# A change to a kernel

A Trainium2 kernel in raw Bass. Each change is traced through the code before it is run; then its result is given, and at the end why.

## The kernel

This version passes the check below. Parts that the changes do not touch are left out, as marked.

~~~python
from contextlib import ExitStack
import math
import concourse.bass as bass
from concourse import mybir
F32 = mybir.dt.float32
F32R = mybir.dt.float32r
I32 = mybir.dt.int32
U32 = mybir.dt.uint32
U8 = mybir.dt.uint8
ALU = mybir.AluOpType
ACT = mybir.ActivationFunctionType
AX_X = mybir.AxisListType.X
P = 128
BANK = 512
# ... lines 15 to 18 left out
def resid_stack_kernel(nc, x, lengths, languages, labels, codebook, log_dt, C_ri, log_A_real, A_imag, D_skip,
                       W1, Wr, A_lang, B_lang, W2, A_lab, B_lab, W3, scale_log, A3_lora, B3_lora, out):
    B, H, L = x.shape
    N = A_imag.shape[1]
    NC = L // P
    E, R, _ = A_lang.shape
    ER = E * R
    NL, _, RL = A_lab.shape
# ... lines 27 to 29 left out
    HB = 2
    TILES = H // HB
    SPAN = 32
    LOWC = ER + E + LR
    C_H, C_LOG, C_LOW = L, L + ER, L + ER + E
    MW = L + LOWC
    EW = L + ER
# ... lines 37 to 39 left out
    assert (B, N, ER, LR, HB * B, L // SPAN) == (64, 64, 128, 160, P, SPAN)
# ... lines 41 to 50 left out
    QO = L // QUARTERS
    QT_TILES = QO // P
    QCOLS = QT_TILES * L
# ... lines 54 to 56 left out
    mask = place("mask", [P, NC, B], I32)
# ... lines 58 to 60 left out
    Mh = place("Mh", [P, NC, MW], F32R)
    Ml = place("Ml", [P, NC, MW], F32R)
    R1h = place("R1h", [P, L], F32R)
    R1l = place("R1l", [P, L], F32R)
    R2s = place("R2s", [3 * RL, L], F32R)
# ... lines 66 to 79 left out
    vq = place("vq", [P, QT_TILES, L], F32)
    dq = [place(f"dq{n}", [P, QT_TILES, L], F32) for n in range(2)]
    step_t = place("step_t", [P, 2, 1024], F32)
    qq = [place(f"quant{q}", [P, QT_TILES, L], F32) for q in range(QUARTERS)]
# ... lines 84 to 97 left out
    A2 = place("A2", [P, NC, L], F32)
    LA = place("LA", [P, NC, NL, RL], F32)
    W2s = place("W2s", [P, 2, L], F32)
    B3s = place("B3s", [2 * R3, L], F32R)
    A3hh = place("A3hh", [2 * R3, L], F32R)
    A3lo = place("A3lo", [2 * R3, L], F32R)
# ... lines 104 to 111 left out
    A3raw = place("A3raw", [R3, L], F32, at=region_q + 4 * (6 * QCOLS + 2 * 1024))
    HH = H // 2
    C_U, C_W, C_CHUNK = slice(SPAN, SPAN + PARTS), slice(SPAN + PARTS, SPAN + 2 * PARTS), SPAN + 2 * PARTS
# ... lines 115 to 121 left out
    coef = place("coef", [P, TILES, 2, 3], F32)
# ... lines 123 to 129 left out
    A_nat = place("A_nat", [P, L], F32, at=region_carry + 4 * 2 * EW)
    Wr_nat = place("Wr_nat", [E, L], F32)
    BwIn = place("BwIn", [P, NC, RL], F32)
    len_i = place("len_i", [P, B], I32)
    len_f = place("len_f", [P, B], F32)
    ids_i = place("ids_i", [P, 2], I32)
    ids_f = place("ids_f", [P, 2], F32)
    lidx = place("lidx", [P, NC, B], F32)
# ... lines 138 to 153 left out
    CB = NC * B
    SB = CB - B
# ... lines 156 to 168 left out
    ZZ = place("ZZ", [P, NC - 1, 2, B], F32, at=at_expo)
# ... lines 170 to 175 left out
    xh, xl, Sl_strip, x0h, x0l = (strips_r[:, :, n * P:(n + 1) * P] for n in (1, 2, 4, 5, 6))
    SL_ROWS = NC // HB
    Sl = Sl_strip[:, :, 0:SB // SL_ROWS]
    O = place("O", [P, L], F32, at=region_lowrank)
# ... lines 180 to 186 left out
    lowTs = place("lowTs", [3 * RL, P], F32R)
    assert cursor[0] <= region_lowrank + 4 * NC * QO, (cursor[0], region_lowrank)
    with ExitStack() as ctx:
        bank = [ctx.enter_context(nc.psum_tensor(f"bank{n}", [P, BANK], F32)) for n in range(8)]
        def sem(name):
            return ctx.enter_context(nc.semaphore(name))
        ld_kgen, ld_codes, ld_ids, ld_d = sem("ld_kgen"), sem("ld_codes"), sem("ld_ids"), sem("ld_d")
        ld_b3, ld_a3, ld_rank, ld_blang, ld_la = sem("ld_b3"), sem("ld_a3"), sem("ld_rank"), sem("ld_blang"), sem("ld_la")
        ld_w1, ld_scale = [sem(f"ld_w1_block{it}") for it in range(NC)], sem("ld_scale")
        ld_c = sem("ld_c")
        ld_w2, ld_w3 = [sem("ld_w2a"), sem("ld_w2b")], [sem(f"ld_w3_tile{t}") for t in range(QT_TILES)]
        kpad_stored = sem("kpad_stored")
        ident_ready, consts_ready, pool_step, bw_ready, e1_ready, a2_ready = (
            sem("ident_ready"), sem("consts_ready"), sem("pool_step"), sem("bw_ready"), sem("e1_ready"), sem("a2_ready"))
        dve_step, act_step, stage_full, stage_free = sem("dve_step"), sem("act_step"), sem("stage_full"), sem("stage_free")
        places_ready, sel_ready, early_done = sem("places_ready"), sem("sel_ready"), sem("early_done")
        nat_rem, nat_sin, nat4_ready = sem("nat_rem"), sem("nat_sin"), sem("nat4_ready")
        tab_rem, tab_sin, tab_pow, tab_out = sem("tab_rem"), sem("tab_sin"), sem("tab_pow"), sem("tab_out")
        exp_ready, exp_done, cols_ready, a3_pad = sem("exp_ready"), sem("exp_done"), sem("cols_ready"), sem("a3_pad")
        kern_full, kern_taken, kernT_full = sem("kern_full"), sem("kern_taken"), sem("kernT_full")
        kf_ready, kh_ready, kl_ready = sem("kf_ready"), sem("kh_ready"), sem("kl_ready")
        b3t_full, b3_hi, b3_lo, qt_main, qt_taken = sem("b3t_full"), sem("b3_hi"), sem("b3_lo"), sem("qt_main"), sem("qt_taken")
        quant_init, quant_done, v_used = sem("quant_init"), sem("quant_done"), sem("v_used")
        v_ready, above_done = sem("v_ready"), sem("above_done")
        qt_full, qt_free, a3_ready = sem("qt_full"), sem("qt_free"), sem("a3_ready")
        m_full, m_taken, m_lo, lowrank_hi, lowrank_lo = sem("m_full"), sem("m_taken"), sem("m_lo"), sem("lowrank_hi"), sem("lowrank_lo")
        passed = {e: sem(f"waits_passed_{e}") for e in ("dve", "pool")}
        def hold(eng, name):
            eng.sem_inc(passed[name], 1)
# ... lines 216 to 239 left out
        mno = {j: n for n, j in enumerate(j for j in order if j[0] == "m")}
        LAST_Q = QUARTERS - 1
        M_LAST = mno["m", LAST_Q, 0]
        KERN_IN = 6
        def m_bank(n):
            return bank[2 + n % 6 if n < M_LAST else 4 + n % 4]
        def m_before(n):
            return max([k + 1 for k in range(n) if m_bank(k) is m_bank(n)], default=0)
        def stage(j):
            return bank[jobno[j] % 2]
        def m_parts(q, mt):
            cols = slice(q * QO, (q + 1) * QO)
            if mt == MT:
                return slice(0, 3 * RL), R2s[:, cols], None
            if mt == NC:
                return slice(0, P), R1h[:, cols], R1l[:, cols]
# ... lines 256 to 261 stand in the diff
                for k in range(PARTS):
                    nc.sync.dma_start(t[k * SPAN:(k + 1) * SPAN, bh, :, :],
                                      bass.AP(x.tensor, bh * SPAN * H * L + HB * i * L + k * SPAN,
                                              [[H * L, SPAN], [P, HB * NC], [1, SPAN]])).then_inc(loaded, 16)
        def load_toep(i):
            for k in range(PARTS):
                src = bass.AP(kpad.tensor, HB * i * 2 * KP + P - SPAN * k - SPAN + 1, [[1, SPAN], [KP, 2 * HB], [1, P]])
                nc.sync.dma_start(toep[k * SPAN:(k + 1) * SPAN, :, :, :].rearrange("p h t m -> p (h t) m").bitcast(F32),
                                  src).then_inc(toep_loaded, 16)
        xq_done, xT_done, xh_done, xl_done = sem("xq_done"), sem("xT_done"), sem("xh_done"), sem("xl_done")
        qb_step, qc_step, bT_done, bh_done, bl_done = sem("qb_step"), sem("qc_step"), sem("bT_done"), sem("bh_done"), sem("bl_done")
        ch_done, cl_done, z_done, z_out = sem("ch_done"), sem("cl_done"), sem("z_done"), sem("z_out")
        scan_step, sk_done, sh_done, sl_done = sem("scan_step"), sem("sk_done"), sem("sh_done"), sem("sl_done")
        t0_done = sem("t0_done")
        conv_done, x0_done, x0h_done, x0l_done = sem("conv_done"), sem("x0_done"), sem("x0h_done"), sem("x0l_done")
        lr_done, gap_done, gexp_done, hg_done = sem("lr_done"), sem("gap_done"), sem("gexp_done"), sem("hg_done")
        hgT_ready, hgTh_done, hgTl_done = sem("hgT_ready"), sem("hgTh_done"), sem("hgTl_done")
        low_done, low3_done, lowT_ready, lowTh_done, lowTl_done = (
            sem("low_done"), sem("low3_done"), sem("lowT_ready"), sem("lowTh_done"), sem("lowTl_done"))
# ... lines 281 to 286 stand in the diff
        with nc.Block() as block:
            @block.sync
            def _(sp):
                def store(i):
                    for hh in range(HB):
                        sp.dma_start(bass.AP(out.tensor, (HB * i + hh) * L, [[H * L, B], [1, L]]),
                                     O[hh * B:(hh + 1) * B, :]).then_inc(out_stored, 16)
                def load_q(i):
                    sp.wait_ge(xq_done, HB * i)
                    load_x(i, X, x_loaded)
                def load_T(i):
                    sp.wait_ge(xT_done, HB * i)
                    load_x(i, XT, xt_loaded)
                def load_within(i):
                    sp.wait_ge(t0_done, HB * i)
                    load_toep(i)
                def load_w2(ot):
                    sp.dma_start(W2s[:, ot % 2, :], W2[ot * P:(ot + 1) * P, :]).then_inc(ld_w2[ot % 2], 16)
                def load_w3(q, t):
                    sp.dma_start(vq[:, t, :], W3[q * QO + t * P:q * QO + (t + 1) * P, :]).then_inc(ld_w3[t], 16)
                sp.dma_start(cb[:, :], bass.AP(codebook.tensor, 0, [[0, P], [1, K_CODES]])).then_inc(ld_codes, 16)
                sp.dma_start(scale8[:, :], scale_log.rearrange("(t p) g a -> t (p g a)", p=P)).then_inc(ld_scale, 16)
                for it in range(NC):
                    sp.dma_start(E1[:, it, 0:L], W1[it * P:(it + 1) * P, :]).then_inc(ld_w1[it], 16)
                load_w2(1)
                sp.dma_start(B3n[:, :, :], B3_lora.rearrange("(t p) r -> p t r", p=P)).then_inc(ld_b3, 16)
                sp.dma_start(A3raw[:, :], A3_lora).then_inc(ld_a3, 16)
                for t in range(QT_TILES):
                    load_w3(0, t)
                def next_w2(ot):
                    sp.wait_ge(stage_full, jobno[("w2t", ot - 2, 1)] + 1)
                    load_w2(ot)
                next_w2(2)
                for it in range(NC):
                    sp.dma_start(E1[:, it, L:EW].rearrange("p (e r) -> p e r", e=E),
                                 B_lang[:, it * P:(it + 1) * P, :].rearrange("e o r -> o e r")).then_inc(ld_blang, 16)
                sp.dma_start(A_nat[:, :], A_lang.rearrange("e r d -> (e r) d")).then_inc(ld_rank, 16)
                sp.dma_start(Wr_nat[:, :], Wr).then_inc(ld_rank, 16)
                sp.dma_start(BwIn[:, :, :], B_lab.rearrange("(t p) r -> p t r", p=P)).then_inc(ld_rank, 16)
                next_w2(3)
                sp.wait_ge(consts_ready, 1)
                sp.dma_start(kpad[:, :, 0:P], zpad[:, :, :]).then_inc(kpad_stored, 16)
                sp.dma_start(Drow[:, :], D_skip.rearrange("(a h) -> a h", a=1)).then_inc(ld_d, 16)
                for it in range(NC):
                    sp.dma_start(LA[:, it, :, :], A_lab[:, it * P:(it + 1) * P, :].rearrange("l i r -> i l r")).then_inc(ld_la, 16)
                def next_w3(q):
                    for t in range(QT_TILES):
                        sp.wait_ge(v_used, QT_TILES * (q - 1) + t + 1)
# ... lines 335 to 341 left out
                sp.wait_ge(stage_full, jobno["a3", 2, 3] + 1)
# ... lines 343 to 345 left out
                load_T(1)
                for part, t, ready in ((0, Kh, kh_ready), (1, Kl, kl_ready)):
                    sp.wait_ge(ready, 1)
                    sp.dma_start(bass.AP(kpad.tensor, part * KP + P, [[2 * KP, H], [1, P]]), t[:, :].bitcast(F32)).then_inc(kpad_stored, 16)
                sp.wait_ge(kpad_stored, 48)
                load_toep(0)
                load_q(2)
                load_within(1)
                load_within(2)
                for i in range(TILES):
                    if i > 0:
                        sp.wait_ge(out_taken, 2 * i + 1)
                        store(i - 1)
                    if i + 3 < TILES:
                        load_q(i + 3)
                    if i + 2 < TILES:
# ... lines 362 to 370 stand in the diff
                to_B, to_C = slice(PARTS, 2 * PARTS), slice(0, PARTS)
                def expand_b(i, first=False):
                    if not first:
                        pool.wait_ge(bT_done, i)
                        pool.wait_ge(qb_step, Q_STEPS * i)
                        hold(pool, "pool")
                    heads = bass.ds(HB * i, HB)
                    for dst, x, e in ((QB, X1T, pow_r), (Q2, X2T, pow_i)):
                        pool.tensor_tensor(dst[:, :, :, :], x[:, heads, to_B].unsqueeze(3).broadcast_to(shape),
                                           e[:, heads, 0:SPAN].unsqueeze(2).broadcast_to(shape), ALU.mult).then_inc(qb_step, 1)
                    pool.wait_ge(qb_step, Q_STEPS * i + 2)
                    pool.tensor_tensor(QB[:, :, :, :], QB[:, :, :, :], Q2[:, :, :, :], ALU.add).then_inc(qb_step, 1)
                def expand_c(i, b_before):
                    if i is not None:
                        pool.wait_ge(ch_done, i)
                        pool.wait_ge(cl_done, i)
                    pool.wait_ge(qb_step, b_before)
                    hold(pool, "pool")
                    i = 0 if i is None else i
                    heads = bass.ds(HB * i, HB)
# ... lines 391 to 416 left out
                pool.iota(lidx[:, :, :], pattern=[[P, NC], [0, B]], base=0, channel_multiplier=1,
# ... lines 418 to 482 left out
                pool.tensor_scalar(E1[:, :, L:EW], E1[:, :, L:EW], 2.0, None, ALU.mult).then_inc(e1_ready, 1)
# ... lines 484 to 488 left out
                for j in order:
                    name, *which = j
                    if j == ("lap", MT - 1):
                        pool.wait_ge(lowrank_hi, 3)
                        pool.tensor_tensor(Ml[:, :, C_H:C_LOW], AT[:, :, :], Mh[:, :, C_H:C_LOW].bitcast(F32), ALU.subtract).then_inc(lowrank_lo, 1)
                        pool.tensor_tensor(Ml[:, :, C_LOW:MW], LAp[:, 0:NC, :], Mh[:, :, C_LOW:MW].bitcast(F32), ALU.subtract).then_inc(lowrank_lo, 1)
# ... lines 495 to 501 left out
                    elif name == "m":
# ... lines 503 to 506 left out
                        if mt == MT:
                            rows = slice(2 * RL, 3 * RL)
# ... lines 509 to 531 left out
                with pool.Fori(0, LAST - 2) as i:
# ... lines 533 to 535 left out
                for i in (LAST - 2, LAST - 1):
                    expand_c(i + 1, Q_STEPS * TILES)
                    c_lo(i + 1)
            @block.tensor
            def _(pe):
# ... lines 541 to 547 left out
                def chunk_states(i, hh, first=False):
# ... lines 549 to 553 left out
                    for n, (w, p) in enumerate(PARTS3):
                        last = pe.matmul(psZ[hh][:, 0:SB].rearrange("p (c b) -> p c b", b=B), (Bh, Bl)[w][:, hh, :],
                                         (xh, xl)[p][:, 0:NC - 1, hh * B:(hh + 1) * B], start=(n == 0), stop=(n == 2))
                    last.then_inc(z_done, 1)
                def within(i, hh, first=False):
# ... lines 559 to 562 left out
                    for n, (w, p) in enumerate(PARTS3):
                        last = pe.matmul(psY[hh][:, :].rearrange("p (c b) -> p c b", b=B), toep[:, hh, w, :],
                                         (xh, xl)[p][:, :, hh * B:(hh + 1) * B], start=(n == 0), stop=False, skip_group_check=True)
                    last.then_inc(t0_done, 1)
                def from_states(i, hh):
# ... lines 568 to 570 left out
                    rows = slice(hh * SL_ROWS, (hh + 1) * SL_ROWS)
                    for n, (w, p) in enumerate(PARTS3):
                        states = Sl[:, rows, :] if p else Sh[:, hh, :].rearrange("p (k n) -> p k n", k=SL_ROWS)
                        last = pe.matmul(psY[hh][:, B:CB].rearrange("p (k n) -> p k n", k=SL_ROWS), (Ch, Cl)[w][:, hh, :], states,
                                         start=False, stop=(n == 2), skip_group_check=True)
                    last.then_inc(conv_done, 1)
                def low_in(i):
                    pe.wait_ge(x0l_done, HB * i + HB)
                    for c in range(NC):
                        for n, (xs, ms) in enumerate(((x0h, Mh), (x0h, Ml), (x0l, Mh))):
                            last = pe.matmul(psL[:, 0:LOWC], xs[:, c, :], ms[:, c, L:MW], start=(c == 0 and n == 0), stop=False,
                                             skip_group_check=True)
                    last.then_inc(lr_done, 1)
                def main(i, part):
                    pe.wait_ge(out_taken, 2 * i + 1)
                    for c in part:
                        for n, (xs, ms) in enumerate(((x0h, Mh), (x0h, Ml), (x0l, Mh))):
                            for nh in range(2):
                                pe.matmul(psO[nh][:, :], xs[:, c, :], ms[:, c, nh * BANK:(nh + 1) * BANK],
                                          start=(c == 0 and n == 0), stop=False)
                def gated_transpose(i):
                    pe.wait_ge(hg_done, i + 1)
                    pe.transpose(psT[:, 0:P], hg[:, :, :].rearrange("p e r -> p (e r)"), ident[:, :]).then_inc(hgT_ready, 1)
                def low_gated(i):
                    pe.wait_ge(hgTl_done, i + 1)
                    for n, (a, b) in enumerate(((hgTh, BLh), (hgTh, BLl), (hgTl, BLh))):
                        last = pe.matmul(psL[:, ER + E:LOWC], a[:, :], b[:, :], start=False, stop=(n == 2), skip_group_check=True)
                    last.then_inc(low_done, 1)
                def low_transpose(i):
                    pe.wait_ge(low3_done, i + 1)
                    pe.transpose(psT[0:3 * RL, P:2 * P], low3[:, :, :].rearrange("p n r -> p (n r)"), ident[:, :]).then_inc(lowT_ready, 1)
                def gated_out(i):
                    for a, b in ((hgTh, R1h), (hgTh, R1l), (hgTl, R1h)):
                        for nh in range(2):
                            pe.matmul(psO[nh][:, :], a[:, :], b[:, nh * BANK:(nh + 1) * BANK], start=False, stop=False)
                def low_out(i):
                    pe.wait_ge(lowTl_done, i + 1)
                    for nh in range(2):
                        last = pe.matmul(psO[nh][:, :], lowTs[:, :], R2s[:, nh * BANK:(nh + 1) * BANK], start=False, stop=True)
                    last.then_inc(out_full, 1)
                def tile(i, next1, next2, next3, first=False):
                    low_in(i)
                    if first:
                        state_transpose(2)
                    main(i, range(0, NC // 2))
                    if next2:
                        chunk_states(i + 2, 0)
                        chunk_states(i + 2, 1)
                    main(i, range(NC // 2, NC))
                    gated_transpose(i)
                    if next1:
                        from_states(i + 1, 0)
                        from_states(i + 1, 1)
                    low_gated(i)
                    gated_out(i)
                    low_transpose(i)
                    if next3:
                        state_transpose(i + 3)
                    if next2:
# ... lines 630 to 635 stand in the diff
                        pe.wait_ge(stage_free, jobno[j] - 1)
                    for n in range(count):
                        last = one(stage(j), n)
                    last.then_inc(stage_full, 1)
                def scale_t():
                    pe.wait_ge(ld_scale, 16)
                    several(("scale",), NC, lambda ps, g: pe.transpose(ps[:, g * NC:(g + 1) * NC], scale8[:, g::NC], ident[0:NC, 0:NC]))
                def b3t(g):
                    if g == 0:
                        pe.wait_ge(ld_b3, 16)
                    for n in range(4):
                        last = pe.transpose(bank[(4, 7)[g]][0:R3, n * P:(n + 1) * P], B3n[:, 4 * g + n, :], ident[:, :])
                    last.then_inc(b3t_full, 1)
                def delta(q, n):
                    t, half = n // 2, n % 2
                    if q == 0 and n == 0:
# ... lines 652 to 655 left out
                    cols = slice(half * BANK, (half + 1) * BANK)
                    factors = ((B3s[:, o:o + P], A3hh[:, cols]), (B3s[:, o:o + P], A3lo[:, cols]))
# ... lines 658 to 681 left out
                def qt0(part):
# ... lines 683 to 685 left out
                    for it in range(part * NC // 2, (part + 1) * NC // 2):
                        pe.wait_ge(e1_ready, it + 1)
                        for n in range(2):
                            last = pe.matmul(bank[2 + n][:, :], A2[:, it, 0:P], E1[:, it, n * BANK:(n + 1) * BANK],
# ... lines 690 to 692 left out
                def qt(kt, part):
# ... lines 694 to 704 left out
                    a, b = ((0, BANK), (BANK, L), (L, EW))[n]
# ... lines 706 to 723 left out
                def kern(part):
# ... lines 725 to 728 left out
                    for g in range(part * H // 16, (part + 1) * H // 16):
                        heads = slice(4 * g, 4 * g + 4)
# ... lines 731 to 764 left out
                        for hh in range(HB):
                            chunk_states(0, hh, first=True)
                    elif j == ("m", LAST_Q, 6):
                        kern_transpose()
                        state_transpose(1)
                    elif j == ("m", LAST_Q, 8):
                        for hh in range(HB):
                            within(0, hh, first=True)
                        for hh in range(HB):
                            from_states(0, hh)
                for hh in range(HB):
                    chunk_states(1, hh)
                for hh in range(HB):
                    within(1, hh)
                pe.wait_ge(m_lo, len(mno))
                tile(0, True, True, True, first=True)
                with pe.Fori(1, LAST - 2) as i:
# ... lines 782 to 788 stand in the diff
                    act.wait_ge(xq_done, HB * i + hh + 1)
                    if not first:
                        act.wait_ge(t0_done, HB * (i - 1) + hh + 1)
                    cols = slice(hh * B, (hh + 1) * B)
                    act.activation(xh[:, :, cols], xq[:, :, cols], ACT.Copy).then_inc(xh_done, 1)
                def b_hi(i, first=False):
                    act.wait_ge(bT_done, i + 1)
                    if not first:
                        act.wait_ge(z_done, HB * i)
                    act.activation(Bh[:, :, :].rearrange("p h s -> p (h s)"), psZ[0][:, 0:2 * P], ACT.Copy).then_inc(bh_done, 1)
                def c_hi(i, first=False):
                    act.wait_ge(qc_step, Q_STEPS * (i + 1))
                    if not first:
                        act.wait_ge(conv_done, HB * i)
                    act.activation(Ch[:, :, :].rearrange("p h (k m) -> p h k m", k=PARTS), QC[:, :, :, :], ACT.Copy).then_inc(ch_done, 1)
                def states_in(i, first=False):
                    if not first:
                        act.wait_ge(sk_done, 2 * HB * i)
                    for hh in range(HB):
                        act.wait_ge(z_done, HB * i + hh + 1)
                        for ri in range(2):
                            act.activation(ZZ[hh * N:(hh + 1) * N, :, ri, :], psZ[hh][ri * N:(ri + 1) * N, 0:SB].rearrange("p (c b) -> p c b", b=B),
                                           ACT.Copy).then_inc(z_out, 1)
                def states_out(i, heads, first=False):
# ... lines 813 to 815 left out
                    for hh in heads:
                        for ri in range(2):
                            act.activation(SK[ri * N:(ri + 1) * N, hh, :].rearrange("p (c b) -> p c b", b=B), ZZ[hh * N:(hh + 1) * N, :, ri, :],
                                           ACT.Copy).then_inc(sk_done, 1)
                def s_hi(i, first=False):
# ... lines 821 to 823 left out
                    act.activation(Sh[:, :, :], SK[:, :, :], ACT.Copy).then_inc(sh_done, 1)
                def x0_hi(i, hh):
                    act.wait_ge(x0_done, HB * i + hh + 1)
                    cols = slice(hh * B, (hh + 1) * B)
                    act.activation(x0h[:, :, cols], xT[:, :, cols], ACT.Copy).then_inc(x0h_done, 1)
# ... lines 829 to 831 left out
                def gated_hi(i):
                    act.wait_ge(hgT_ready, i + 1)
                    act.activation(hgTh[:, :], psT[:, 0:P], ACT.Copy).then_inc(hgTh_done, 1)
                def low_hi(i):
                    act.wait_ge(lowT_ready, i + 1)
                    act.activation(lowTs[:, :], psT[0:3 * RL, P:2 * P], ACT.Copy).then_inc(lowTh_done, 1)
                def take_out(i, first=False):
                    act.wait_ge(out_full, i + 1)
                    if not first:
                        act.wait_ge(out_stored, 32 * i)
                    for nh in range(2):
                        act.activation(O[:, nh * BANK:(nh + 1) * BANK], psO[nh][:, :], ACT.Copy).then_inc(out_taken, 1)
                def tile(i, next1, next2, next3, first=False, second=False):
                    if not first:
                        take_out(i - 1, second)
                    if next2:
                        for hh in range(HB):
                            x_hi(i + 2, hh)
                    if first:
                        b_hi(2)
                    if next1:
                        c_hi(i + 1)
                        states_out(i + 1, (0,))
                    gate_exp(i)
                    if next1:
                        states_out(i + 1, (1,))
                        s_hi(i + 1)
                    if next2:
                        states_in(i + 2)
                    gated_hi(i)
                    if next1:
                        x0_hi(i + 1, 0)
                    low_hi(i)
                    if next1:
                        x0_hi(i + 1, 1)
                    if next3:
                        b_hi(i + 3)
# ... lines 869 to 873 left out
                def take(j, out, in_, scale=1.0):
                    act.wait_ge(stage_full, jobno[j] + 1)
                    act.activation(out, in_, ACT.Copy, scale=scale).then_inc(stage_free, 1)
                def sines(k):
                    act.wait_ge(tab_rem, k + 1)
                    rows = slice(k * HH, (k + 1) * HH)
# ... lines 880 to 886 left out
                def state_columns():
                    act.wait_ge(tab_pow, 1)
                    act.activation(X1T[lo_n, :, PARTS:], pow_r[lo_n, :, C_W], ACT.Copy)
                    act.activation(X1T[hi_n, :, PARTS:], pow_i[hi_n, :, C_W], ACT.Copy)
                    act.activation(X2T[lo_n, :, PARTS:], pow_i[lo_n, :, C_W], ACT.Copy, scale=-1.0)
                    act.activation(X2T[hi_n, :, PARTS:], pow_r[hi_n, :, C_W], ACT.Copy)
                    for hh, rows in enumerate((lo_n, hi_n)):
                        for n, (t, scale) in enumerate(((pow_r, 1.0), (pow_i, 1.0), (pow_i, -1.0))):
                            last = act.activation(coef[rows, :, :, n], t[rows, hh:H:HB, C_CHUNK:MULT], ACT.Copy, scale=scale)
                    last.then_inc(cols_ready, 1)
                def kernel_rows():
                    act.activation(Vt[lo_n, :, :], pow_r[lo_n, :, 0:SPAN], ACT.Copy)
                    act.activation(Vt[hi_n, :, :], pow_i[hi_n, :, 0:SPAN], ACT.Copy).then_inc(cols_ready, 1)
                lo_n, hi_n = slice(0, N), slice(N, 2 * N)
# ... lines 901 to 905 left out
                act.dma_start(len_i[:, :], bass.AP(lengths.tensor, 0, [[0, P], [1, B]])).then_inc(ld_ids, 16)
                for hh in range(HB):
                    rows = slice(hh * B, (hh + 1) * B)
# ... lines 909 to 916 left out
                def init_quarter(q):
                    act.activation(qq[q][:, :, :].rearrange("p t k -> p (t k)"), cb[:, 0:1].to_broadcast([P, QCOLS]), ACT.Copy).then_inc(quant_init, 1)
# ... lines 919 to 922 left out
                for j in order:
# ... lines 924 to 926 left out
                    elif name == "b3t":
                        g = which[0]
                        act.wait_ge(b3t_full, g + 1)
                        act.activation(B3s[0:R3, g * BANK:(g + 1) * BANK], bank[(4, 7)[g]][0:R3, :], ACT.Copy, scale=0.5).then_inc(b3_hi, 1)
                        if g == 1:
                            act.wait_ge(ld_a3, 16)
                            for rows in (slice(0, R3), slice(R3, 2 * R3)):
                                act.activation(A3hh[rows, :], A3raw[:, :], ACT.Copy).then_inc(b3_hi, 1)
                    elif name == "delta":
# ... lines 936 to 938 left out
                        take(j, dq[q % 2][:, n // 2, n % 2 * BANK:(n % 2 + 1) * BANK], stage(j)[:, :])
# ... lines 940 to 962 left out
                    elif name == "qt0" or (name == "qt" and which[1] == 2):
# ... lines 964 to 972 left out
                        act.activation(QT[:, kt, 0:BANK], bank[s][:, :], ACT.Copy)
                        act.activation(QT[:, kt, BANK:L], bank[s + 1][:, :], ACT.Copy).then_inc(qt_taken, 1)
                    elif name == "qt":
# ... lines 976 to 979 left out
                        act.activation(QT[:, kt, L:EW], bank[4 + 3 * (kt % 2)][:, 0:ER], ACT.Copy).then_inc(qt_free, 1)
# ... lines 981 to 987 left out
                    elif name == "lap":
# ... lines 989 to 992 left out
                        if mt == MT - 1:
                            act.wait_ge(stage_free, jobno[j] + 1)
                            act.activation(Mh[:, :, C_H:C_LOW], AT[:, :, :], ACT.Copy).then_inc(lowrank_hi, 1)
                            act.activation(Mh[:, :, C_LOW:MW], LAp[:, 0:NC, :], ACT.Copy).then_inc(lowrank_hi, 1)
                            act.activation(BLh[:, :], LAp[:, NC, :], ACT.Copy).then_inc(lowrank_hi, 1)
# ... lines 998 to 1004 left out
                    else:
# ... lines 1006 to 1009 left out
                        act.activation(hi, m_bank(n)[rows, 0:QO], ACT.Copy)
# ... lines 1011 to 1014 left out
                        act.activation(m32[rows, n % 2, :], m_bank(n)[rows, 0:QO], ACT.Copy).then_inc(m_taken, 1)
# ... lines 1016 to 1029 left out
                        elif j == ("m", LAST_Q, 5):
                            states_in(0, first=True)
                            act.wait_ge(kern_full, 1)
                            for a in range(4):
                                rows = slice(a * SPAN, (a + 1) * SPAN)
                                act.activation(Kt[:, :, a::4], bank[2][rows, 0:4 * H].rearrange("p (g h k) -> p h k g", h=4, k=PARTS)[:, a, :, :],
                                               ACT.Copy).then_inc(kern_taken, 1)
                        elif j == ("m", LAST_Q, 6):
                            c_hi(0, first=True)
                            act.wait_ge(kernT_full, 1)
                            act.activation(Kh[:, :], bank[3][0:H, 0:P], ACT.Copy).then_inc(kh_ready, 1)
                            states_out(0, range(HB), first=True)
                            s_hi(0, first=True)
                            b_hi(1)
                        elif j == ("m", LAST_Q, 8):
                            for hh in range(HB):
                                x_hi(1, hh)
                for hh in range(HB):
                    x0_hi(0, hh)
                states_in(1)
                act.sem_inc(out_taken, 1)
                tile(0, True, True, True, first=True)
                tile(1, True, True, True, second=True)
                with act.Fori(2, LAST - 2) as i:
                    tile(i, True, True, True)
# ... lines 1055 to 1061 stand in the diff
                    if hh == 0:
                        dve.wait_ge(x_loaded, 16 * X_LOADS * (i + 1))
                    if not first:
                        dve.wait_ge(xl_done, HB * (i - 1) + hh + 1)
                        hold(dve, "dve")
                    dve.transpose(xq[:, :, hh * B:(hh + 1) * B].rearrange("p c (h b) -> p h c b", h=HB),
                                  X[:, :, hh * NC:(hh + 1) * NC, ::-1]).then_inc(xq_done, 1)
                def turn_T(i, hh, first=False):
                    if hh == 0:
                        dve.wait_ge(xt_loaded, 16 * X_LOADS * (i + 1))
                    if not first:
                        dve.wait_ge(x0l_done, HB * (i - 1) + hh + 1)
                        hold(dve, "dve")
                    dve.transpose(xT[:, :, hh * B:(hh + 1) * B].rearrange("p c (h b) -> p h c b", h=HB),
                                  XT[:, :, hh * NC:(hh + 1) * NC, :]).then_inc(xT_done, 1)
                def x_lo(i, hh):
                    dve.wait_ge(xh_done, HB * i + hh + 1)
                    cols = slice(hh * B, (hh + 1) * B)
                    dve.tensor_tensor(xl[:, :, cols], xq[:, :, cols], xh[:, :, cols].bitcast(F32), ALU.subtract).then_inc(xl_done, 1)
# ... lines 1081 to 1084 left out
                ODD, BEFORE_ODD, EVEN, BEFORE_EVEN = slice(1, 7, 2), slice(0, 6, 2), slice(2, 7, 2), slice(1, 6, 2)
                LEVELS = ((0, ODD, BEFORE_ODD), (1, slice(3, 4), slice(1, 2)), (1, slice(5, 6), slice(3, 4)), (0, EVEN, BEFORE_EVEN))
                def carry(i, level):
# ... lines 1088 to 1092 left out
                    hold(dve, "dve")
                    dve.scalar_tensor_tensor(ZZ[:, dst, :, :], ZZ[:, src, :, :], coef[:, bass.ds(i, 1), power, 0],
                                             ZZ[:, dst, :, :], ALU.mult, ALU.add).then_inc(scan_step, 1)
                def carry_across(i, level):
                    power, dst, src = LEVELS[level]
                    dve.wait_ge(scan_step, SCAN_STEPS * i + 3 * level + 1)
                    hold(dve, "dve")
                    for to, of, n in ((0, 1, 2), (1, 0, 1)):
                        dve.scalar_tensor_tensor(ZZ[:, dst, to, :], ZZ[:, src, of, :], coef[:, bass.ds(i, 1), power, n],
# ... lines 1102 to 1107 left out
                def select(i, hh):
                    dve.wait_ge(conv_done, HB * i + hh + 1)
                    hold(dve, "dve")
                    dve.copy_predicated(xT[:, :, hh * B:(hh + 1) * B], mask[:, :, :],
                                        psY[hh][:, :].rearrange("p (c b) -> p c b", b=B)).then_inc(x0_done, 1)
                def x0_lo(i, hh):
                    dve.wait_ge(x0h_done, HB * i + hh + 1)
                    cols = slice(hh * B, (hh + 1) * B)
                    dve.tensor_tensor(x0l[:, :, cols], xT[:, :, cols], x0h[:, :, cols].bitcast(F32), ALU.subtract).then_inc(x0l_done, 1)
                GATE_STEPS, GATE_EARLY = 10, 4
                def gate(i, part):
# ... lines 1119 to 1125 left out
                    if part == 0:
                        dve.wait_ge(lr_done, i + 1)
                        step(dve.tensor_tensor(logit, psL[:, ER:ER + E], langbias[:, :], ALU.add))
                        hold(dve, "dve")
# ... lines 1130 to 1156 left out
                def low_lo(i):
                    dve.wait_ge(lowTh_done, i + 1)
                    part = lowTs[RL:2 * RL, :]
                    dve.tensor_tensor(part, psT[RL:2 * RL, P:2 * P], part.bitcast(F32), ALU.subtract).then_inc(lowTl_done, 1)
                def tile(i, next1, next2):
                    if next2:
                        turn_q(i + 2, 0)
                    if next1:
                        carry(i + 1, 0)
                    if next2:
                        turn_q(i + 2, 1)
                    if next1:
                        carry_across(i + 1, 0)
                    if next2:
                        b_lo(i + 2)
                    if next1:
                        carry(i + 1, 1)
                    if next2:
                        x_lo(i + 2, 0)
                    if next1:
                        carry_across(i + 1, 1)
                    if next2:
                        x_lo(i + 2, 1)
                    if next1:
                        carry(i + 1, 2)
                        carry_across(i + 1, 2)
                        carry(i + 1, 3)
                        carry_across(i + 1, 3)
                    gate(i, 0)
                    if next1:
                        turn_T(i + 1, 0)
                        turn_T(i + 1, 1)
                    gate(i, 1)
                    if next1:
                        s_lo(i + 1)
                    gated_lo(i)
                    if next1:
                        select(i + 1, 0)
                    low_select(i)
                    if next1:
                        select(i + 1, 1)
                        x0_lo(i + 1, 0)
                    low_lo(i)
                    if next1:
                        x0_lo(i + 1, 1)
# ... lines 1202 to 1263 left out
                step(dve.tensor_tensor(mask[:, :, :], lidx[:, :, :], len_f[:, :].unsqueeze(1).broadcast_to([P, NC, B]), ALU.is_lt))
# ... lines 1265 to 1279 left out
                for g in range(2):
                    cols = slice(g * BANK, (g + 1) * BANK)
                    dve.wait_ge(b3_hi, g + 1)
                    dve.scalar_tensor_tensor(B3s[R3:2 * R3, cols], bank[(4, 7)[g]][0:R3, :], 0.5, B3s[0:R3, cols].bitcast(F32),
# ... lines 1284 to 1287 left out
                CH = step_t.shape[2]
# ... lines 1289 to 1291 left out
                def rise_from(k, at, vf, qf):
                    k = nc.s_assert_within(k, 0, K_CODES - 1 - FIXED, skip_runtime_bounds_check_because="k is below n_kept")
                    assert n_ch == 2
                    for c in range(n_ch):
                        dve.wait_ge(dve_step, at - 1 + c)
                        dve.tensor_scalar(step_t[:, c, :], vf[:, c * CH:(c + 1) * CH], kept_tau[:, FIXED:][:, bass.ds(k, 1)], rise[:, FIXED:][:, bass.ds(k, 1)],
                                          ALU.is_gt, ALU.mult).then_inc(dve_step, 1)
                    for c in range(n_ch):
                        cols = slice(c * CH, (c + 1) * CH)
                        dve.wait_ge(dve_step, at + c + 1)
                        dve.tensor_tensor(qf[:, cols], qf[:, cols], step_t[:, c, :], ALU.add).then_inc(dve_step, 1)
                def nat_rest():
# ... lines 1304 to 1330 left out
                    lo_n, hi_n = slice(0, N), slice(N, 2 * N)
# ... lines 1332 to 1338 left out
                    for s in range(2):
                        cols = slice(s * N, (s + 1) * N)
                        step(dve.tensor_copy(nat4[:, 0, cols], dtA_re))
                        last = dve.tensor_copy(nat4[:, 1, cols], dtA_im)
# ... lines 1343 to 1347 left out
                for q in range(QUARTERS):
                    tiles = slice(q * QT_TILES, (q + 1) * QT_TILES)
# ... lines 1350 to 1362 left out
                    for bit in reversed(range(BITS)):
                        worth = 1 << bit
                        with dve.If((n_kept & worth) > 0):
# ... lines 1366 to 1373 left out
                            hold(dve, "dve")
# ... lines 1375 to 1391 left out
                def angles(half):
                    rows = slice(half * HH, (half + 1) * HH)
# ... lines 1394 to 1402 left out
                for half in range(2):
                    rows = slice(half * HH, (half + 1) * HH)
# ... lines 1405 to 1446 left out
                for level in range(2, len(LEVELS)):
                    carry(0, level)
                    carry_across(0, level)
                dve.wait_ge(kh_ready, 1)
                dve.tensor_tensor(Kl[:, :], bank[3][0:H, 0:P], Kh[:, :].bitcast(F32), ALU.subtract).then_inc(kl_ready, 1)
                read(4)
                s_lo(0)
                b_lo(1)
                for hh in range(HB):
                    x_lo(1, hh)
                for hh in range(HB):
                    select(0, hh)
                read(6)
                for hh in range(HB):
                    x0_lo(0, hh)
                with dve.Fori(0, LAST - 1) as i:
# ... lines 1463 to 1468 stand in the diff
        "L3_cond_lora_B"]
def kernel(**inputs):
    import numpy as np
    import concourse.bacc as bacc
    from concourse.bass_utils import run_bass_kernel_spmd
    nc = bacc.Bacc("TRN2", target_bir_lowering=False, num_devices=1, dynamic_dma_scratch_size=1024)
    arrays, args = {}, []
    for name in _INS:
        a = np.ascontiguousarray(inputs[name])
        arrays[f"in_{name}"] = a
        args.append(nc.dram_tensor(f"in_{name}", a.shape, mybir.dt.from_np(a.dtype), kind="ExternalInput").ap())
    shape = inputs["x"].shape
    args.append(nc.dram_tensor("out_x", shape, F32, kind="ExternalOutput").ap())
    resid_stack_kernel(nc, *args)
    r = run_bass_kernel_spmd(nc, [arrays], core_ids=[0])
    return r.results[0]["out_x"]
~~~

## The check

Each version is built for the chip and then run in the instruction-level simulator with its race detector on. The run must end, and the outputs must be finite and agree with the reference within bounds. A version can fail by a data race, a semaphore race, a deadlock, NaN or inf, wrong values, a read of memory that it has not written, or a refusal by the build. The simulator fills memory that was never written with NaN and refuses most reads of bytes that still belong to an earlier tile. The race detector takes semaphore waits and drains, with what follows from them, as order. Queue order serves between TensorE's matmuls and transposes, except in the row-tile case below; on another engine it does not order a compute instruction's write after an earlier compute instruction's read, whatever the distance. It also counts as data races, when nothing orders them, two engines on one PSUM bank and 32-partition quadrant, reads included; two matmuls from different row tiles of one tiling mode into one bank and quadrant; and two Pool instructions in which different Q7 cores both read or both write the same 16 partitions, the cores being counted from each operand's start partition. A wait on an engine's compute instruction covers its earlier compute instructions. Most reads of SBUF or PSUM bytes last written under another tensor's name are refused, padding included.

## Change 1, to the kernel above

~~~diff
--- before.py
+++ after.py
@@ -256,6 +256,7 @@
             return slice(0, P), Mh[:, mt, cols], Ml[:, mt, cols]
         x_loaded, xt_loaded, out_stored = sem("x_loaded"), sem("xt_loaded"), sem("out_stored")
         toep_loaded = sem("toep_loaded")
+        end_taken = sem("end_taken")
         X_LOADS = HB * P // SPAN
         def load_x(i, t, loaded):
             for bh in range(HB):
@@ -281,6 +282,7 @@
         out_full, out_taken, gate_step, gate_low = sem("out_full"), sem("out_taken"), sem("gate_step"), sem("gate_low")
         psZ, psY, psO, psL, psT = bank[0:2], bank[2:4], bank[4:6], bank[6], bank[7]
         LAST = TILES - 1
+        END = L - BANK // 2
         Q_STEPS = 3
         SCAN_STEPS = 12
         PARTS3 = ((0, 0), (0, 1), (1, 0))
@@ -362,9 +364,13 @@
                         load_T(i + 2)
                     if i + 3 < TILES:
                         load_within(i + 3)
-                sp.wait_ge(out_taken, 2 * TILES + 1)
-                store(LAST)
-                sp.wait_ge(out_stored, 32 * TILES)
+                sp.wait_ge(out_taken, 2 * LAST + 2)
+                for hh in range(HB):
+                    sp.dma_start(bass.AP(out.tensor, (HB * LAST + hh) * L, [[H * L, B], [1, BANK]]),
+                                 O[hh * B:(hh + 1) * B, 0:BANK]).then_inc(out_stored, 16)
+                sp.wait_ge(end_taken, 2)
+                sp.dma_start(bass.AP(out.tensor, HB * LAST * L + BANK, [[H * L, B], [1, BANK]]), O[0:B, BANK:L]).then_inc(out_stored, 16)
+                sp.wait_ge(out_stored, 32 * TILES + 32)
             @block.gpsimd
             def _(pool):
                 shape = [P, HB, PARTS, SPAN]
@@ -630,6 +636,23 @@
                         within(i + 2, 0)
                         within(i + 2, 1)
                     low_out(i)
+                def last_tile(i):
+                    low_in(i)
+                    main(i, range(0, 4))
+                    gated_transpose(i)
+                    main(i, range(4, 5))
+                    low_gated(i)
+                    main(i, range(5, 6))
+                    low_transpose(i)
+                    gated_out(i)
+                    main(i, range(6, NC - 1))
+                    c = NC - 1
+                    pe.wait_ge(lowTl_done, i + 1)
+                    for nh in range(2):
+                        cols = slice(nh * BANK, (nh + 1) * BANK)
+                        for xs, ms in ((x0h, Mh), (x0h, Ml), (x0l, Mh)):
+                            pe.matmul(psO[nh][:, :], xs[:, c, :], ms[:, c, cols], start=False, stop=False)
+                        pe.matmul(psO[nh][:, :], lowTs[:, :], R2s[:, cols], start=False, stop=True).then_inc(out_full, 1)
                 pe.wait_ge(ident_ready, 1)
                 def several(j, count, one):
                     if jobno[j] >= 2:
@@ -782,7 +805,7 @@
                     tile(i, True, True, True)
                 tile(LAST - 2, True, True, False)
                 tile(LAST - 1, True, False, False)
-                tile(LAST, False, False, False)
+                last_tile(LAST)
             @block.scalar
             def _(act):
                 def x_hi(i, hh, first=False):
@@ -1055,7 +1078,13 @@
                 tile(LAST - 2, True, True, False)
                 tile(LAST - 1, True, False, False)
                 tile(LAST, False, False, False)
-                take_out(LAST)
+                act.wait_ge(out_full, LAST + 1)
+                act.wait_ge(out_stored, 32 * LAST)
+                act.activation(O[:, 0:BANK], psO[0][:, :], ACT.Copy).then_inc(out_taken, 1)
+                act.wait_ge(out_full, LAST + 2)
+                act.activation(O[:, BANK:END], psO[1][:, 0:END - BANK], ACT.Copy).then_inc(end_taken, 1)
+                act.wait_ge(end_taken, 2)
+                act.dma_start(bass.AP(out.tensor, (HB * LAST + 1) * L + BANK, [[H * L, B], [1, BANK]]), O[B:2 * B, BANK:L]).then_inc(out_stored, 16)
             @block.vector
             def _(dve):
                 def turn_q(i, hh, first=False):
@@ -1463,6 +1492,10 @@
                     tile(i, True, True)
                 tile(LAST - 1, True, False)
                 tile(LAST, False, False)
+                dve.wait_ge(out_full, LAST + 2)
+                dve.wait_ge(out_stored, 32 * LAST)
+                hold(dve, "dve")
+                dve.tensor_copy(O[:, END:L], psO[1][:, END - BANK:BANK]).then_inc(end_taken, 1)
 _INS = ["x", "itok_B_8_3872", "itok_B_0_7", "itok_B_0_2", "condB_codebook", "L0_cond_log_dt", "L0_cond_C",
         "L0_cond_log_A_real", "L0_cond_A_imag", "L0_cond_D", "L1_cond_W", "L1_cond_Wr", "L1_cond_A", "L1_cond_B",
         "L2_cond_W", "L2_cond_lora_A", "L2_cond_lora_B_w", "L3_cond_weight", "L3_cond_scale_log", "L3_cond_lora_A",
~~~

### Trace

1. The diff, hunk by hunk.
- Hunk 1 adds the semaphore `end_taken`.
- Hunk 2 adds `END = L - BANK // 2`.
- Hunk 3 (SP) replaces `store(LAST)` by two stores of `O[.., 0:BANK]` after `out_taken >= 2*LAST+2` and one store of `O[0:B, BANK:L]` after `end_taken >= 2`; the final wait becomes `out_stored >= 32*TILES+32`.
- Hunk 4 (PE) adds `last_tile`, which reorders `main`, `gated_transpose`, `low_gated`, `low_transpose` and `gated_out`, and closes `psO[0]` and `psO[1]` with one `out_full` increment each.
- Hunk 5 calls `last_tile(LAST)` in place of `tile(LAST, ...)`.
- Hunk 6 (ACT) replaces `take_out(LAST)` by a copy of `psO[0]`, a copy of `psO[1][:, 0:END-BANK]` and a DMA of `O[B:2*B, BANK:L]`.
- Hunk 7 (DVE) adds a copy of `psO[1][:, END-BANK:BANK]` to `O[:, END:L]`.

2. Numbers. The assert gives `L // SPAN == SPAN`, so L = 1024, NC = 8, B = 64, HB = 2, BANK = 512 and END = 768. `psO = bank[4:6]`, so `psO[0]` is bank 4 and `psO[1]` is bank 5. H is not printed; LAST = TILES - 1 stays symbolic.

3. Does `last_tile` cover every product once? `main` runs c = 0..3, 4, 5, then `range(6, 7)` = 6. The tail runs c = 7 for nh = 0 and 1 with the same three pairs. `gated_out` and the `lowTs` by `R2s` matmul each appear once per half. `start=(c == 0 and n == 0)` fires only in the first `main` call, once on bank 4 and once on bank 5; everything later has `start=False`. The sum holds the same terms in another order.

4. Do the moved PE waits still have producers? `gated_transpose` waits `hg_done >= LAST+1`; the DVE line that raises it is left out. The printed `gate` part 0 waits `lr_done`, which `low_in` raises first in `last_tile`. `low_gated` waits `hgTl_done`, downstream of `hgT_ready`, raised by the earlier `gated_transpose`. `low_transpose` waits `low3_done`, and `low_done` is raised before it. `gated_out` reads `hgTh` and `hgTl` after the `hgTl_done` wait in `low_gated`. `lowTs` is read after `pe.wait_ge(lowTl_done, i + 1)`, the wait that `low_out` carried. The relative order of these five waiting steps equals that of `tile`, so no cycle is introduced.

5. `out_full`. Tiles 0..LAST-1 each add 1, giving LAST. The closing matmul on bank 4 brings LAST+1 and the one on bank 5 brings LAST+2. The Trainium skill, "TensorE: Matmul & The Clock Gate", states that matmuls start and end in program order, so each value names one matmul. ACT's `take_out(LAST-1)` waits for LAST, and PE cannot pass it early, since `main(LAST)` waits `out_taken >= 2*LAST+1`. When ACT reads bank 4 at LAST+1, PE is writing bank 5 only: different banks.

6. `out_taken`. `act.sem_inc(out_taken, 1)` gives 1; `take_out(0)` gives 3; `take_out(k)` gives 2k+3; `take_out(LAST-1)` gives 2*LAST+1. The new copy of `psO[0]` gives 2*LAST+2, the value SP waits for. The stores of `O[.., 0:BANK]` therefore follow their writer.

7. `out_stored`. `store(i-1)` for i = 1..LAST adds 32 each: 32*LAST in all. ACT and DVE both wait for 32*LAST before writing O. Could a later store fill that count? SP's new stores wait for `out_taken >= 2*LAST+2`, which follows ACT's wait on 32*LAST; the two `BANK:L` stores wait for `end_taken >= 2`, which follows both ACT's and DVE's waits. The DVE wait is not ordered before SP's two `0:BANK` stores, but it is ordered no earlier than needed: those stores start only once all 32*LAST increments have landed, so the value 32*LAST is reached in one way. After that come two SP stores, one more SP store and one ACT store, 64 in all: 32*LAST+64 = 32*TILES+32, which matches the final wait.

8. Output coverage. Columns 0:512 of both heads go by the SP loop. Columns 512:1024 of head `HB*LAST` go from `O[0:64]` by SP, and of head `HB*LAST+1` from `O[64:128]` by ACT. Each access pattern is 64 rows of 512 elements, same dtype, a plain copy. `O[:, 512:768]` is written by ACT and `O[:, 768:1024]` by DVE, both under the name O; `end_taken` has exactly these two increments and both waits ask for 2, the full count. Every stored byte has a writer before its read.

9. Bank 5 at the end. ACT runs `act.wait_ge(out_full, LAST + 2)` and then `act.activation(O[:, BANK:END], psO[1][:, 0:END - BANK], ACT.Copy)`, a read of bank 5, columns 0:256, partitions 0..127. DVE runs `dve.wait_ge(out_full, LAST + 2)`, `dve.wait_ge(out_stored, 32 * LAST)`, `hold(dve, "dve")` and then `dve.tensor_copy(O[:, END:L], psO[1][:, END - BANK:BANK])`, a read of bank 5, columns 256:512, partitions 0..127. Is there a wait that puts one read after the other?
- DVE's waits: `out_full` comes from PE, whose last wait on an ACT semaphore chain lies before ACT's bank 5 read, because that read itself waits for this same increment. `out_stored >= 32*LAST` comes from the stores of tile LAST-1. `hold` is only `eng.sem_inc(passed[name], 1)` and waits for nothing.
- ACT's waits: `act.wait_ge(end_taken, 2)` stands after its read, not before it. Its earlier waits do not involve the DVE copy.

Both reads are released by one increment and neither waits on the other. The columns are disjoint, but the Trainium skill, "PSUM — Partial Sum Buffer", states that a ScalarE read and a VectorE read on one bank and quadrant collide even at disjoint columns, and the check counts two engines on one bank and quadrant as a data race, reads included. Here all four quadrants of bank 5 are shared. The nearby pair `low_hi` and `low_lo` on bank 7 is separated by `dve.wait_ge(lowTh_done, i + 1)`; the new pair has no such line. This is an unordered PSUM bank conflict.

10. Remaining places. Bank 7 in `last_tile`: `low_transpose` writes it after `low_gated` has waited `hgTl_done`, which follows the earlier bank 7 reads as far as the printed lines go; `gated_lo` is left out. The operands of the DVE copy are fp32 PSUM to fp32 SBUF, 128 by 256 on both sides, which VectorE may do. The change adds one semaphore and no SBUF or PSUM space; the semaphore total cannot be formed from the printed lines.

11. Weighing. The counts of `out_full`, `out_taken`, `out_stored` and `end_taken` agree, the accumulation is complete, and no wait lacks its producer. The one fault found is in step 9: ACT and DVE read bank 5 in the same quadrants with no semaphore or drain between them, and the missing order does not depend on the schedule. The forecast is that the run reaches the last tile and the race detector reports a data race on `psO[1]`.

Verdict before the run: it fails with a data race (chance of passing: 4 in 100).

### Result

The version failed with a data race.

~~~text
PsumBankConflict: PSUM bank conflict (core 0): DVE READ(bank5) and the earlier Activation READ(bank5) both use PSUM bank 5, partitions 0-31, and nothing orders them: the earlier instruction is Activation instruction #872 and engine DVE is only synchronized with Activation instructions through #870.
Prior Instruction I-3789 : ACT Activation wait:S[out_full]>=33 out=[dt.float32@O_148_set+512:[[1024, 128], [1, 256]]] in=[dt.float32@bank5_set:[[512, 128], [1, 256]], 0, 1, 0] func=ActivationFunctionType.Copy  update:S[end_taken]++1
Current Instruction I-6332 : DVE TensorCopy out=[dt.float32@O_148_set+768:[[1024, 128], [1, 256]]] in=[dt.float32@bank5_set+256:[[512, 128], [1, 256]]]  update:S[end_taken]++1
~~~

## Trying a fix

Step 9 found it. Activation #872 (I-3789, `out_full` >= 33, so LAST = 31) and DVE I-6332 read bank5 from columns 0 and 256, and DVE knows Activation only through #870. Splitting by partitions, 64 each, puts them on different quadrants and keeps both copies concurrent; a wait would serialise them.

~~~diff
--- before.py
+++ after.py
@@ -283,5 +283,4 @@
         psZ, psY, psO, psL, psT = bank[0:2], bank[2:4], bank[4:6], bank[6], bank[7]
         LAST = TILES - 1
-        END = L - BANK // 2
         Q_STEPS = 3
         SCAN_STEPS = 12
@@ -1083,5 +1082,5 @@
                 act.activation(O[:, 0:BANK], psO[0][:, :], ACT.Copy).then_inc(out_taken, 1)
                 act.wait_ge(out_full, LAST + 2)
-                act.activation(O[:, BANK:END], psO[1][:, 0:END - BANK], ACT.Copy).then_inc(end_taken, 1)
+                act.activation(O[0:B, BANK:L], psO[1][0:B, :], ACT.Copy).then_inc(end_taken, 1)
                 act.wait_ge(end_taken, 2)
                 act.dma_start(bass.AP(out.tensor, (HB * LAST + 1) * L + BANK, [[H * L, B], [1, BANK]]), O[B:2 * B, BANK:L]).then_inc(out_stored, 16)
@@ -1496,5 +1495,5 @@
                 dve.wait_ge(out_stored, 32 * LAST)
                 hold(dve, "dve")
-                dve.tensor_copy(O[:, END:L], psO[1][:, END - BANK:BANK]).then_inc(end_taken, 1)
+                dve.tensor_copy(O[B:2 * B, BANK:L], psO[1][B:2 * B, :]).then_inc(end_taken, 1)
 _INS = ["x", "itok_B_8_3872", "itok_B_0_7", "itok_B_0_2", "condB_codebook", "L0_cond_log_dt", "L0_cond_C",
         "L0_cond_log_A_real", "L0_cond_A_imag", "L0_cond_D", "L1_cond_W", "L1_cond_Wr", "L1_cond_A", "L1_cond_B",
~~~

With B = 64, ACT reads quadrants 0 and 1 of bank 5 and DVE quadrants 2 and 3, so they share none. The two copies still fill `O[:, BANK:L]` once, and every semaphore count stays. Both stores still wait for `end_taken` >= 2. A second fault in the reordered `last_tile`, where `gate` and `gated_lo` are partly left out, could show now; that risk is small. Chance of passing: 91 in 100.

The patched version passed the check.

The run confirms that splitting bank 5 by partitions clears the conflict and that `last_tile` passes with it; the patched version was not run on a chip. The patch cures the fault and adds no order: ACT and DVE may still copy at the same time. It gives up only the column split and `END`. The printed lines show no other place to mend.

## Why change 1 failed

The deciding rule is in the check's text and in the Trainium skill, "PSUM — Partial Sum Buffer": two engines on one bank and 32-partition quadrant collide, reads and disjoint columns included, while different quadrants of one bank do not. In the tile steps of the original kernel only ACT's `take_out` reads `psO` in the printed lines, after `out_full`. By that page a chip would be harmed too when the reads overlap: status 1004 and wrong read data (not run).

The trace in hindsight. Step 9 decided it, and it holds. The sentence of step 4 on "these five waiting steps" is false if `gated_out`, which that step also walks through, is counted among them: `last_tile` puts `low_transpose` before `gated_out`, while `tile` has them the other way round. `gated_out` carries no wait, so the order of the waits and the step's conclusion hold. Steps 4 and 10 rested on left-out lines (`hg_done`, `low3_done`, `gated_lo`), and step 10 left the semaphore total open. The version built, which settles that total. The patched version leaves `last_tile` untouched and passes, which settles the reordered waits and the bank 7 accesses for the simulator.

To carry over. When the evacuation of a PSUM tile is split between ScalarE and VectorE, check whether the two parts lie in the same bank and 32-partition quadrant; if they do and nothing orders the two reads, disjoint columns do not separate them. Give the parts different banks, split by partitions at a quadrant boundary, or order one read after the other, for instance by a wait on its semaphore.
